# A change to a kernel

A Trainium2 kernel in raw Bass. Each change is traced through the code before it is run; then its result is given, and at the end why.

## The inputs

From the reference program:

~~~python
kernel_name = 'mk_sandwich_d2_jaxref_r8_ab87f9'
~~~

The reference program's inputs, by name, type and shape:

~~~text
L0_attn_hidden_states: float32 [2, 1024, 256]
L0_attn_W_qkv: float32 [256, 6144]
L0_attn_W_ab: float32 [256, 2080]
L0_attn_conv_w: float32 [6144, 4]
L0_attn_A_log: float32 [16]
L0_attn_dt_bias: float32 [16]
L0_attn_o_norm_w: float32 [128]
L0_attn_W_o: float32 [2048, 256]
L0_ffn_gate_w: int32 [1024, 256]
L0_ffn_gate_scale: float32 [1024]
L0_ffn_up_w: int32 [1024, 256]
L0_ffn_up_scale: float32 [1024]
L0_ffn_down_w: int32 [256, 1024]
L0_ffn_down_scale: float32 [256]
L1_attn_W_qkv: float32 [256, 768]
L1_attn_b_qkv: float32 [768]
L1_attn_W_dense: float32 [256, 256]
L1_attn_b_dense: float32 [256]
L1_ffn_w_router: float32 [256, 16]
L1_ffn_we1: float32 [16, 256, 128]
L1_ffn_we3: float32 [16, 256, 128]
L1_ffn_we2: float32 [16, 128, 256]
L1_ffn_ws1: float32 [256, 512]
L1_ffn_ws3: float32 [256, 512]
L1_ffn_ws2: float32 [512, 256]
~~~

## The kernel

This version passes the check below. Parts that the changes do not touch are left out, as marked.

~~~python
from contextlib import ExitStack
import numpy as np
import concourse.bass as bass
from concourse import mybir
F32 = mybir.dt.float32
BF16 = mybir.dt.bfloat16
I32 = mybir.dt.int32
ALU = mybir.AluOpType
ACT = mybir.ActivationFunctionType
AX = mybir.AxisListType
ds = bass.ds
P = 128
B, T, D = 2, 1024, 256
NC = T // P
KD = D // P
LN_EPS = 1e-5
H, DK = 16, 128
HP = H // 2
U = 2 * B
TAPS = 4
HALO = TAPS - 1
CW = P + HALO
# ... lines 23 to 28 stand in the diff
E, EH, TOPK = 16, 128, 4
NSH = 4
NEG = -1e30
class PerSlot:
    def __init__(self, sem, n, lead=1):
        self.sem, self.n, self.lead = sem, n, lead
    def after(self, s):
        return (s + self.lead + 1) * self.n
    def step(self, s, k):
        return (s + self.lead) * self.n + k
    def before(self, s):
        return (s + self.lead) * self.n
class Counter:
    def __init__(self, sem):
        self.sem, self.v = sem, 0
# ... lines 44 to 49 left out
    def sb(self, name, shape, dt=F32, ctx=None):
        return (ctx or self.ctx).enter_context(self.nc.sbuf_tensor(name, shape, dt))
    def sem(self, name, ctx=None):
        x = (ctx or self.ctx).enter_context(self.nc.semaphore(name))
        if ctx is not None:
            self.phase.append(x)
        return x
# ... lines 57 to 63 left out
def residual_and_norm(nc, tools, tag, bank, ident, half, X, Y, put, x_in=None, store=None, loads_ahead=None):
    DEPTH = 4
    AHEAD = 2
    with ExitStack() as ctx:
# ... lines 68 to 90 left out
        with nc.Block() as block:
            @block.sync
            def _(sp):
                if loads_ahead is not None:
                    loads_ahead(sp)
                if x_in is not None:
                    for b in range(B):
                        sp.dma_start(X[:, :, b, :], x_in[b].rearrange("(c p) d -> p c d", p=P)).then_inc(x_loaded, 16)
# ... lines 99 to 104 left out
            def _(dve):
                if x_in is not None:
                    dve.wait_ge(x_loaded, 16 * B)
                if Y:
# ... lines 109 to 114 left out
                    nc.vector.tensor_scalar(rstd[:, :, :, 0], mv[:, :, :, 1], LN_EPS, None, ALU.add).then_inc(y_var, 1)
# ... lines 116 to 132 left out
                nc.vector.tensor_scalar(rstd2[:, :, :, 0], mv2[:, :, :, 1], LN_EPS, None, ALU.add).then_inc(x_var, 1)
# ... lines 134 to 141 left out
            def _(pool):
                if Y:
# ... lines 144 to 147 left out
                    for t in range(NC * B):
                        pool.wait_ge(y_normed, t + 1)
                        nc.gpsimd.tensor_tensor(X[:, t // B, t % B, :], X[:, t // B, t % B, :], yn[:, t // B, t % B, :],
                                                ALU.add).then_inc(x_added, 1)
# ... lines 152 to 158 left out
            def _(pe):
                if put is None:
                    return
                for c in range(NC):
                    for b in range(B):
# ... lines 164 to 167 left out
                        for k in range(KD):
                            last = nc.tensor.transpose(bank[t % DEPTH][:, k * P:(k + 1) * P], normed[:, t % DEPTH, k * P:(k + 1) * P],
                                                       ident[:])
                        last.then_inc(transposed, 1)
            @block.scalar
            def _(act):
                if put is None:
                    return
                for c in range(NC):
                    for b in range(B):
                        t = c * B + b
# ... lines 179 to 185 stand in the diff
        def sem(name):
            return tools.sem("dr_" + name, ctx)
# ... lines 188 to 214 left out
        with nc.Block() as block:
# ... lines 216 to 222 left out
            def _(pe):
# ... lines 224 to 233 left out
                nc.tensor.matmul(bank[1][:, 0:NC * B * H], cumsum_mask[:], gf, start=True, stop=True).then_inc(sums_ready, 1)
                nc.tensor.matmul(bank[2][:, 0:NC * B * H], ones[:], gf, start=True, stop=True).then_inc(sums_ready, 1)
# ... lines 236 to 252 left out
            def _(dve):
# ... lines 254 to 257 left out
                nc.vector.tensor_tensor(z[:], ab[:, :, 0:H], dtb_all, ALU.add).then_inc(abs_steps, 1)
# ... lines 259 to 263 left out
                nc.vector.scalar_tensor_tensor(g_all[:], z[:], 0.0, absz[:], ALU.max, ALU.add).then_inc(g_steps, 1)
# ... lines 265 to 269 left out
                nc.vector.tensor_scalar(beta[:], beta[:], 1.0, None, ALU.add).then_inc(beta_steps, 1)
# ... lines 271 to 320 left out
        Ex = sb("Ex", [P, U, P])
# ... lines 322 to 328 stand in the diff
        QSg = sb("QSg", [P, U, P])
# ... lines 330 to 341 left out
        half_u = half[:, 0:1].broadcast_to([P, 2 * U])
        credited = []
        def per_slot(name, n, first):
            x = PerSlot(sem(name), n, lead=2)
            if first > -2:
                credited.append((x.sem, (first + 2) * n))
            return x
        xc_in = per_slot("xc_in", 1, -2)
        W_ok = per_slot("W_ok", 1, -2)
        W_dma = sem("W_dma")
        projected = per_slot("projected", 6, -2)
        convolved = per_slot("convolved", 6, -2)
# ... lines 354 to 368 left out
        kq_ready = per_slot("kq_ready", 2, -1)
# ... lines 370 to 383 stand in the diff
        gate_projected = per_slot("gate_projected", 1, 0)
# ... lines 385 to 392 left out
        y_ready = per_slot("y_ready", 1, 0)
# ... lines 394 to 405 left out
        out_ready = per_slot("out_ready", 1, 0)
# ... lines 407 to 412 stand in the diff
            return v[:, :, :, 0, :], v[:, :, :, 1, :]
        with nc.Block() as block:
            @block.gpsimd
            def _(pool):
                for t in (QK, Vn, Xm, AM, Ktok, w, rq):
                    nc.gpsimd.memset(t[:, 1], 0.0)
# ... lines 419 to 425 stand in the diff
            def _(sp):
# ... lines 427 to 432 stand in the diff
                def load_pair(hp):
                    for k in range(KD):
                        for kind, t in enumerate(KINDS):
                            sp.dma_start(Wp[:, k, kind, :, :], A_qkv[k * P:(k + 1) * P, ds(t * H * DK + hp * 2 * DK, 2 * DK)]
                                         .rearrange("p (h n) -> p h n", h=2)).then_inc(W_dma, 16)
# ... lines 438 to 468 stand in the diff
                    pool.sem_inc(settles, 1)
                def stage_x(s, c):
                    pool.wait_ge(projected.sem, projected.before(s))
                    settled()
# ... lines 473 to 475 left out
                def stage_gate(s, c):
                    pool.wait_ge(gate_projected.sem, gate_projected.before(s))
                    settled()
# ... lines 479 to 481 left out
                def stage_back(s):
# ... lines 483 to 485 left out
                    settled()
                    nc.gpsimd.tensor_copy(vecB[:], vecB_all[:, ds(s, 1), :, :].rearrange("p a v u -> p (a v) u")
                                          ).then_inc(vecB_in.sem, 1)
                def stage_front(s):
                    pool.wait_ge(exp_ready.sem, exp_ready.before(s))
                    pool.wait_ge(decay_ready.sem, decay_ready.before(s))
# ... lines 492 to 501 stand in the diff
                    pool.wait_ge(v_scaled.sem, v_scaled.before(s))
                    nc.gpsimd.tensor_tensor(nk[:], ss[:, 0:U], rs[:, 0:U], ALU.mult).then_inc(nk_ready.sem, 1)
                    nc.gpsimd.tensor_tensor(rk2[:], rs[:, 0:U], rs[:, 0:U], ALU.mult).then_inc(rk2_ready.sem, 1)
                    pool.wait_ge(rk2_ready.sem, rk2_ready.after(s))
                    pool.wait_ge(am_ready.sem, am_ready.before(s))
                    pool.wait_ge(vecF_in.sem, vecF_in.after(s))
                    nc.gpsimd.tensor_tensor(negc[:], rk2[:], vecF[:, 0, :], ALU.mult).then_inc(c_ready.sem, 1)
                def weights(s, par):
                    pool.wait_ge(exp_ready.sem, exp_ready.after(s))
# ... lines 511 to 527 stand in the diff
                    settled()
                    nc.gpsimd.tensor_copy(rq[:, par], rs[:, U:2 * U]).then_inc(rq_kept.sem, 1)
                def out_factors(s, par):
# ... lines 531 to 537 left out
                    settled()
                    nc.gpsimd.tensor_scalar(f3[:], f2[:], 1.0 / DK, LN_EPS * DK, ALU.mult, ALU.add).then_inc(f_steps.sem, 1)
                    pool.wait_ge(f_steps.sem, f_steps.step(s, 3))
                    nc.gpsimd.tensor_tensor(f4[:], f3[:], half_u[:, 0:U], ALU.pow).then_inc(f_steps.sem, 1)
                    pool.wait_ge(f_steps.sem, f_steps.step(s, 4))
                    nc.gpsimd.tensor_tensor(f[:], f4[:], rq[:, par], ALU.mult).then_inc(f_steps.sem, 1)
# ... lines 544 to 552 stand in the diff
                        for par in range(2):
                            c = cc * 2 + par
                            s = q * NC + c
                            other = 1 - par
                            stage_back(s)
# ... lines 558 to 567 stand in the diff
            @block.scalar
            def _(act):
# ... lines 570 to 574 left out
                def qkv_to_silu(s, par):
                    act.wait_ge(convolved.sem, convolved.before(s))
# ... lines 577 to 600 left out
                def copy_y(s):
                    act.wait_ge(y_ready.sem, y_ready.after(s))
# ... lines 603 to 620 left out
                    nc.scalar.activation(ZT[:], bank[7][:].rearrange("p (u n) -> p u n", u=U), ACT.Copy,
                                         scale=onorm[:, 0:1]).then_inc(zt_copied.sem, 1)
# ... lines 623 to 629 stand in the diff
                        if l < LEVELS - 1:
                            nc.scalar.activation(t1, b[:, 128:256].rearrange("p (u m n) -> p u m n", u=2, n=n), ACT.Copy)
                        nc.scalar.activation(x2, b[:, 256:384].rearrange("p (u m n) -> p u m n", u=2, n=n), ACT.Copy
                                             ).then_inc(tx_copied.sem, 1)
# ... lines 634 to 636 left out
                with act.Fori(0, HP) as q:
                    with act.Fori(0, NC // 2) as cc:
                        for par in range(2):
                            s = q * NC + cc * 2 + par
                            other = 1 - par
# ... lines 642 to 653 stand in the diff
                            copy_level(s, par, 5)
                            copy_zt(s)
                            copy_level(s, par, 6)
# ... lines 657 to 664 left out
            def _(dve):
                def convolve(s, i):
                    kind, hh = i // 2, i % 2
                    dve.wait_ge(projected.sem, projected.step(s, i + 1))
                    if i == 0:
                        dve.wait_ge(W_ok.sem, W_ok.after(s))
# ... lines 671 to 675 left out
                    nc.vector.tensor_scalar(out, src[:, :, 0:P], cw[:, hh, kind, 0:1], None, ALU.mult).then_inc(taps.sem, 1)
                    for j in range(1, TAPS):
# ... lines 678 to 680 left out
                        ins.then_inc((taps if j < TAPS - 1 else convolved).sem, 1)
                def right_sides(s, par):
# ... lines 683 to 685 left out
                    for u in range(U):
                        nc.vector.scalar_tensor_tensor(RHS[:, u, :], bank[5][:, u * P:(u + 1) * P], vecB[:, 0, u:u + 1],
                                                       Vn[:, par, u, :], ALU.mult, ALU.add).then_inc(rhs_ready.sem, 1)
# ... lines 689 to 693 left out
                def update_state(s):
                    dve.wait_ge(su_ready.sem, su_ready.after(s))
                    for u in range(U):
                        last = nc.vector.scalar_tensor_tensor(S[:, u, :], S[:, u, :], vecB[:, 2, u:u + 1],
                                                              bank[5][:, u * P:(u + 1) * P], ALU.mult, ALU.subtract)
                    last.then_inc(s_updated.sem, 1)
# ... lines 700 to 709 left out
                def add_out(s, acc):
                    dve.wait_ge(out_ready.sem, out_ready.after(s))
                    nc.vector.tensor_tensor(acc, acc, bank[7][:], ALU.add).then_inc(out_added.sem, 1)
                def copy_norms(s):
                    dve.wait_ge(ss_ready.sem, ss_ready.after(s))
                    dve.wait_ge(nk_ready.sem, nk_ready.before(s))
                    nc.vector.tensor_scalar(ss[:], bank[1][:, 0:2 * U], L2_EPS, None, ALU.add).then_inc(ss_copied.sem, 1)
                def scale_v(s, par):
                    dve.wait_ge(v_turned.sem, v_turned.after(s))
                    dve.wait_ge(nk_ready.sem, nk_ready.after(s))
                    nc.vector.tensor_tensor(Vn[:, par], bank[4][:].rearrange("p (u n) -> p u n", u=U),
                                            nk[:].rearrange("p (u a) -> p u a", a=1).broadcast_to([P, U, P]),
                                            ALU.mult).then_inc(v_scaled.sem, 1)
                def make_am(s, par):
# ... lines 724 to 726 left out
                    for u in range(U):
                        dve.wait_ge(kq_ready.sem, kq_ready.step(s, u // 2 + 1))
                        o = (u % 2) * 2 * P
                        nc.vector.scalar_tensor_tensor(
                            AM[:, par, u, :, :], bank[5 + u // 2][:, o:o + 2 * P].rearrange("p (a n) -> p a n", a=2),
                            negc[:, u:u + 1], Ex[:, u:u + 1, :].broadcast_to([P, 2, P]),
                            ALU.mult, ALU.mult).then_inc(am_ready.sem, 1)
# ... lines 734 to 748 stand in the diff
                for i in range(6):
                    convolve(-2, i)
                copy_norms(-1)
                scale_v(-1, 0)
# ... lines 753 to 755 left out
                with dve.Fori(0, HP) as q:
                    with dve.Fori(0, NC // 2) as cc:
                        for par in range(2):
# ... lines 759 to 784 stand in the diff
                right_sides(s, 1)
                weigh_y(s, 1)
                update_state(s)
# ... lines 788 to 791 left out
            def _(pe):
                def project(s, i):
                    kind, hh = i // 2, i % 2
                    if i == 0:
                        pe.wait_ge(W_ok.sem, W_ok.after(s))
                        pe.wait_ge(xc_in.sem, xc_in.after(s))
                        pe.wait_ge(exp_ready.sem, exp_ready.after(s))
                    elif i == 1:
                        pe.wait_ge(ss_copied.sem, ss_copied.after(s))
                    else:
                        pe.wait_ge(convolved.sem, convolved.step(s, i - 1))
                    for k in range(KD):
                        last = nc.tensor.matmul(bank[i % 2][:, 0:B * CW].rearrange("p (b n) -> p b n", b=B),
                                                Wp[:, k, kind, hh, :], xc[:, k, :, :], start=(k == 0), stop=(k == KD - 1))
                    last.then_inc(projected.sem, 1)
# ... lines 807 to 820 left out
                def sum_decays(s):
                    pe.wait_ge(vecF_in.sem, vecF_in.after(s))
                    pe.wait_ge(convolved.sem, convolved.before(s))
# ... lines 824 to 828 left out
                def turn_k(s, par):
                    pe.wait_ge(qk_silu.sem, qk_silu.after(s))
                    pe.wait_ge(out_added.sem, out_added.before(s))
                    for u in range(U):
                        last = nc.tensor.transpose(bank[7][:, u * P:(u + 1) * P], QK[:, par, 0, u, :], ident[:])
                    last.then_inc(k_turned.sem, 1)
# ... lines 835 to 856 left out
                def meet_state(s, par):
                    pe.wait_ge(am_ready.sem, am_ready.before(s))
# ... lines 859 to 861 left out
                def solve(s, par):
                    pe.wait_ge(rhs_ready.sem, rhs_ready.after(s))
                    pe.wait_ge(tx_copied.sem, tx_copied.before(s))
                    each_unit(bank[5], lambda u: Xm[:, par, u, :], lambda u: RHS[:, u, :]).then_inc(y_ready.sem, 1)
                def apply_y(s, par):
                    pe.wait_ge(y_copied.sem, y_copied.after(s))
                    pe.wait_ge(qs_scaled.sem, qs_scaled.after(s))
                    each_unit(bank[6], lambda u: AM[:, par, u, 1, :], lambda u: Y[:, u, :]).then_inc(my_ready.sem, 1)
                    pe.wait_ge(yw_ready.sem, yw_ready.after(s))
                    each_unit(bank[5], lambda u: Ktok[:, par, u, :], lambda u: Yw[:, u, :]).then_inc(su_ready.sem, 1)
                def turn_z(s, k_copies):
                    pe.wait_ge(k_copied.sem, k_copies)
                    pe.wait_ge(z_scaled.sem, z_scaled.after(s))
                    for u in range(U):
                        last = nc.tensor.transpose(bank[7][:, u * P:(u + 1) * P], Zf[:, u, :], ident[:])
                    last.then_inc(z_turned.sem, 1)
                def output(s):
                    pe.wait_ge(zt_copied.sem, zt_copied.after(s))
                    pe.wait_ge(Wo_ok.sem, Wo_ok.after(s))
                    for b in range(B):
                        for hh in range(2):
# ... lines 883 to 902 stand in the diff
                                                    AM[:, par, 2 * gi + u, 0, :], t1[:, u], start=True, stop=True)
# ... lines 904 to 922 stand in the diff
                sum_decays(-1)
                turn_k(-1, 0)
# ... lines 925 to 927 left out
                for i in range(6):
                    project(-1, i)
                with pe.Fori(0, HP) as q:
                    with pe.Fori(0, NC // 2) as cc:
                        for par in range(2):
# ... lines 933 to 958 stand in the diff
                            project(s, 4)
                            multiply_at(s, par, 6)
                            output(s)
                            multiply_tx(s, par, 6)
                            project(s, 5)
# ... lines 964 to 989 left out
def int_ffn(nc, tools, bank, XT, Yt, weights):
    IT = FI // P
    NB = NC * B // 4
    with ExitStack() as ctx:
        def sb(name, shape, dt=F32):
            return tools.sb("ff_" + name, shape, dt, ctx)
        def sem(name):
            return tools.sem("ff_" + name)
# ... lines 998 to 1006 left out
        y_ready = PerSlot(sem("y_ready"), 4)
# ... lines 1008 to 1012 left out
        with nc.Block() as block:
            @block.sync
            def _(sp):
                for x in (g_silu, h_ready, y_ready, y_scaled, gu_ready):
                    sp.sem_inc(x.sem, x.n)
        with nc.Block() as block:
            @block.tensor
            def _(pe):
                pe.wait_ge(w_made, 2)
                with pe.Fori(0, NB) as n:
# ... lines 1023 to 1032 left out
                    for j in range(4):
# ... lines 1034 to 1037 left out
                        last.then_inc(y_ready.sem, 1)
# ... lines 1039 to 1047 left out
            def _(dve):
                for i in range(3):
                    dve.wait_ge(w_loaded[i], 16)
                    nc.vector.tensor_scalar(Wf[:, i, :], Wi[:, i, :], -128.0, None, ALU.add).then_inc(w_made, 1)
                dve.wait_ge(scales_loaded, 48)
                with dve.Fori(0, NB) as n:
                    for i in range(IT):
                        dve.wait_ge(g_silu.sem, g_silu.step(n, i + 1))
                        if i == 0:
                            dve.wait_ge(y_ready.sem, y_ready.before(n))
# ... lines 1058 to 1085 left out
def attention(nc, tools, PS, bank, ident16, causal16, diag16, XT, Yt, weights):
    NB = NC * B // 4
    with ExitStack() as ctx:
        def sb(name, shape, dt=F32):
            return tools.sb("at_" + name, shape, dt, ctx)
        def sem(name):
            return tools.sem("at_" + name)
# ... lines 1093 to 1191 left out
        TERMS = ((0, 0), (0, 1), (1, 0), (1, 1), (0, 2), (2, 0))
        MR = 3
        ROWS = MR + len(TERMS) * AD
        units = [(hh, b) for hh in range(2) for b in range(B)]
        NU = len(units)
# ... lines 1197 to 1214 left out
        LOADS = 1 + 2 * len(TERMS)
# ... lines 1216 to 1241 left out
        with nc.Block() as block:
            @block.sync
            def _(sp):
# ... lines 1245 to 1251 left out
                for h in range(AH):
# ... lines 1253 to 1257 left out
                    for n, parts in enumerate(TERMS):
                        at = MR + n * AD
# ... lines 1260 to 1278 left out
            def _(pe):
# ... lines 1280 to 1320 left out
                def pv(s, u, kt):
# ... lines 1322 to 1324 left out
                    for n, (k, i, tiles) in enumerate(pieces):
# ... lines 1326 to 1328 left out
                        at = first[kt] + i - kt
# ... lines 1330 to 1337 left out
                with pe.Fori(0, AH // 2) as g:
                    for u in range(NU):
                        s = g * NU + u
                        nu = (u + 1) % NU
                        loads = (g + 1 + (u + 1) // NU) * 16 * LOADS
# ... lines 1343 to 1354 left out
            def _(act):
                def exps(s):
                    for n, (kt, i, tiles) in enumerate(pieces):
                        act.wait_ge(scored_t.sem, scored_t.step(s, n + 1))
                        at = first[kt] + i - kt
# ... lines 1360 to 1426 left out
class ExpertWeights:
    NE = NSH + E
# ... lines 1429 to 1445 left out
def experts(nc, tools, bank, ident, XT, Yt, weights):
    NB = NC * B // 4
    NE = NSH + E
    NTL = NC * B
    with ExitStack() as ctx:
        def sb(name, shape, dt=F32):
            return tools.sb("ex_" + name, shape, dt, ctx)
        def sem(name):
            return tools.sem("ex_" + name)
# ... lines 1455 to 1493 left out
                    def step(n, ins):
                        ins.then_inc(steps, 1)
                        dve.wait_ge(steps, n)
# ... lines 1497 to 1528 left out
        y_ready = PerSlot(sem("y_ready"), NE)
# ... lines 1530 to 1537 left out
        with nc.Block() as block:
            @block.tensor
            def _(pe):
# ... lines 1541 to 1547 left out
                def down(n, e):
# ... lines 1549 to 1556 left out
                    last.then_inc(y_ready.sem, 1)
# ... lines 1558 to 1572 left out
            def _(dve):
                def gated(n, e):
                    dve.wait_ge(silu.sem, silu.step(n, e + 1))
                    dve.wait_ge(y_ready.sem, y_ready.step(n, e - 1))
                    nc.vector.tensor_tensor(gT[:, e % 2, :], bank[2 + e % 2][:], sg[:, e % 2, :], ALU.mult).then_inc(g_ready.sem, 1)
                def add(n, e):
                    dve.wait_ge(y_ready.sem, y_ready.step(n, e + 1))
                    if e < NSH - 1:
                        dve.sem_inc(y_added.sem, 1)
# ... lines 1582 to 1597 left out
def two_layers(nc, A, out):
    with ExitStack() as ctx:
        tools = Tools(nc, ctx)
        PS = ctx.enter_context(nc.psum_tensor("PS", [P, 8, 512], F32))
        bank = [PS[:, i, :] for i in range(8)]
        X = tools.sb("X", [P, NC, B, D])
        Yt = tools.sb("Yt", [P, NC, B, D])
        ident = tools.sb("ident", [P, P])
        cumsum_mask = tools.sb("cumsum_mask", [P, P])
        level0 = tools.sb("level0", [P, P])
        level0_t = tools.sb("level0_t", [P, P])
        level_masks = tools.sb("level_masks", [P, LEVELS - 1, 64])
        causal = tools.sb("causal", [P, U * P])
        causal16 = tools.sb("causal16", [P, U * P], BF16)
        diag16 = tools.sb("diag16", [P, P], BF16)
        ident16 = tools.sb("ident16", [P, P], BF16)
        ones = tools.sb("ones", [P, P])
        half = tools.sb("half", [P, 1])
        consts_loaded = tools.sem("consts_loaded")
        consts_made = tools.sem("consts_made")
        with nc.Block() as block:
            @block.sync
            def _(sp):
                at = 0
                for t, n in ((ident, P), (cumsum_mask, P), (level0, P), (level0_t, P), (level_masks, 64 * (LEVELS - 1)), (causal, U * P)):
                    dst = t[:].rearrange("p a n -> p (a n)") if t is level_masks else t[:]
                    sp.dma_start(dst, A["masks"][:, at:at + n]).then_inc(consts_loaded, 16)
# ... lines 1625 to 1633 left out
            def _(pool):
# ... lines 1635 to 1637 left out
                nc.gpsimd.affine_select(out=diag16[:], in_=diag16[:], compare_op=ALU.is_ge, fill=NEG, base=0,
                                        pattern=[[-1, P]], channel_multiplier=1)
        with ExitStack() as c1:
# ... lines 1641 to 1643 left out
            residual_and_norm(nc, tools, "n0", bank, ident, half, X, None, put_chunks, x_in=A["x"])
            with nc.Block() as block:
                @block.gpsimd
                def _(pool):
# ... lines 1648 to 1650 left out
                    nc.gpsimd.tensor_copy(rows[:, 1:NC, :, 0:HALO], rows[:, 0:NC - 1, :, P:CW])
# ... lines 1652 to 1658 stand in the diff
            XT = tools.sb("XT", [P, KD, NC * B * P], F32, c1)
# ... lines 1660 to 1664 left out
            with ExitStack() as c3:
                ffn_weights = FfnWeights(tools, c3, A["gate_w"], A["gate_s"], A["up_w"], A["up_s"], A["down_w"], A["down_s"])
                residual_and_norm(nc, tools, "n1", bank, ident, half, X, rotated, put_tokens, loads_ahead=ffn_weights.load)
                int_ffn(nc, tools, bank, XT, Yt, ffn_weights)
            with ExitStack() as c3:
                attention_weights = AttentionWeights(tools, c3, A["at_wq"], A["at_bq"], A["at_cs"], A["at_wv"], A["at_bv"],
                                                     A["L1_W_dense"], A["L1_b_dense"])
                residual_and_norm(nc, tools, "n2", bank, ident, half, X, plain, put_tokens, loads_ahead=attention_weights.load)
                attention(nc, tools, PS, bank, ident16, causal16, diag16, XT, Yt, attention_weights)
            with ExitStack() as c3:
                expert_weights = ExpertWeights(tools, c3, A["w_router"], A["tri"], A["w1"], A["w3"], A["w2"])
                residual_and_norm(nc, tools, "n3", bank, ident, half, X, plain, put_tokens, loads_ahead=expert_weights.load)
                experts(nc, tools, bank, ident, XT, Yt, expert_weights)
            residual_and_norm(nc, tools, "n4", bank, ident, half, X, plain, None, store=out)
def constants():
# ... lines 1680 to 1682 left out
    level0 = (r == c) | ((r // 2 == c // 2) & (r > c))
# ... lines 1684 to 1738 left out
~~~

## The check

Each version is built for the chip and then run in the instruction-level simulator with its race detector on. The run must end, and the outputs must be finite and agree with the reference within bounds. A version can fail by a data race, a semaphore race, a deadlock, NaN or inf, wrong values, a read of memory that it has not written, or a refusal by the build. The simulator fills memory that was never written with NaN and refuses most reads of bytes that still belong to an earlier tile.

## Change 1, to the kernel above

~~~diff
--- before.py
+++ after.py
@@ -23,6 +23,9 @@
 L2_EPS = 1e-6
 KINDS = (1, 0, 2)
 LEVELS = 7
+BLK = 16
+FIRST = 4
+SOLVED = LEVELS - FIRST
 SLOTS = HP * NC
 FI = 1024
 AH, AD = 16, 16
@@ -179,7 +182,7 @@
                         act.wait_ge(transposed, t + 1)
                         put(act, c, b, bank[t % DEPTH][:, 0:KD * P].rearrange("p (k n) -> p k n", k=KD)).then_inc(laid, 1)
 def delta_rule(nc, tools, bank, cst, X, Xc, Acc, A_qkv, A_ab, A_conv, A_alog, A_dt, A_onorm, A_wo):
-    ident, half, cumsum_mask, ones, ident16, causal16, level0, level0_t, level_masks = cst
+    ident, half, cumsum_mask, ones, ident16, causal16, level_masks = cst
     with ExitStack() as ctx:
         def sb(name, shape, dt=F32):
             return tools.sb("dr_" + name, shape, dt, ctx)
@@ -322,7 +325,11 @@
         AM = sb("AM", [P, 2, U, 2, P])
         Tm = sb("Tm", [P, U, P])
         Xm = sb("Xm", [P, 2, U, P])
-        Lv = sb("Lv", [P, LEVELS - 1, U, P])
+        Lv = sb("Lv", [P, SOLVED, U, P])
+        Db = sb("Db", [P // BLK * U, BLK, BLK])
+        Dt = sb("Dt", [P // BLK * U, BLK, BLK])
+        Dm = sb("Dm", [P // BLK * U, BLK * BLK // 4])
+        zeros = sb("zeros", [P, U, P])
         RHS = sb("RHS", [P, U, P])
         Y = sb("Y", [P, U, P])
         Yw = sb("Yw", [P, U, P])
@@ -370,14 +377,19 @@
         decay_ready = per_slot("decay_ready", 1, -1)
         exp_ready = per_slot("exp_ready", 1, -1)
         am_ready = per_slot("am_ready", U, -1)
-        diag_filled = per_slot("diag_filled", 1, -1)
-        x0_ready = per_slot("x0_ready", 1, -1)
+        base_steps = per_slot("base_steps", 2 * (BLK - 2), 0)
+        base_done = per_slot("base_done", 2, 0)
+        diag_filled = per_slot("diag_filled", 1, 0)
+        x_out = per_slot("x_out", 32 * (P // BLK), 0)
+        x_in = per_slot("x_in", 32, 0)
+        am_out = per_slot("am_out", 16 * (P // BLK), -1)
+        am_in = per_slot("am_in", 16, -1)
         w_ready = per_slot("w_ready", 1, -1)
         rq_kept = per_slot("rq_kept", 1, -1)
-        at_ready = per_slot("at_ready", 2 * LEVELS, 0)
-        masked = per_slot("masked", 2 * LEVELS, 0)
-        tx_ready = per_slot("tx_ready", 2 * (LEVELS - 1), 0)
-        tx_copied = per_slot("tx_copied", 2 * (LEVELS - 1), 0)
+        at_ready = per_slot("at_ready", 2 * SOLVED, 0)
+        masked = per_slot("masked", 2 * SOLVED, 0)
+        tx_ready = per_slot("tx_ready", 2 * SOLVED, 0)
+        tx_copied = per_slot("tx_copied", 2 * SOLVED, 0)
         xg_in = per_slot("xg_in", 1, 0)
         Wg_dma = sem("Wg_dma")
         Wg_ok = per_slot("Wg_ok", 1, 0)
@@ -407,6 +419,10 @@
         out_added = per_slot("out_added", 1, 0)
         cleared = sem("cleared")
         settles = sem("settles")
+        images_cleared = sem("images_cleared")
+        A_blocks = nc.dram_tensor("dr_blocks", (P // BLK, U, BLK, BLK), F32, kind="Internal").ap()
+        A_x = nc.dram_tensor("dr_x", (P, U, P), F32, kind="Internal").ap()
+        A_t = nc.dram_tensor("dr_t", (P, U, P), F32, kind="Internal").ap()
         grp = lambda t, gi: t[:, 2 * gi:2 * gi + 2]
         def halves(ap, n):
             v = ap.rearrange("p u (m two n) -> p u m two n", two=2, n=n)
@@ -419,7 +435,8 @@
                 for t in (S, vecB):
                     nc.gpsimd.memset(t[:], 0.0)
                 nc.gpsimd.memset(Acc[:], 0.0)
-                for l in range(LEVELS - 1):
+                nc.gpsimd.memset(zeros[:], 0.0)
+                for l in range(SOLVED):
                     nc.gpsimd.tensor_copy(Lv[:, l, :, :], ident[:].rearrange("p (a n) -> p a n", a=1).broadcast_to([P, U, P]))
                 nc.gpsimd.memset(Wo[:], 0.0).then_inc(cleared, 1)
             @block.sync
@@ -427,6 +444,10 @@
                 for x, v in credited:
                     sp.sem_inc(x, v)
                 sp.sem_inc(Wo_ok.sem, 1)
+                sp.wait_ge(cleared, 1)
+                sp.dma_start(A_x, zeros[:]).then_inc(images_cleared, 16)
+                sp.dma_start(A_t, zeros[:]).then_inc(images_cleared, 16)
+                sp.wait_ge(images_cleared, 32)
         with nc.Block() as block:
             @block.sync
             def _(sp):
@@ -438,31 +459,65 @@
                     for kind, t in enumerate(KINDS):
                         for hh in range(2):
                             sp.dma_start(cw[:, hh, kind, :], A_conv[ds(t * H * DK + (hp * 2 + hh) * DK, DK), :]).then_inc(W_dma, 16)
-                def load_gate_and_out(q):
+                def load_gate(q):
                     sp.wait_ge(gate_projected.sem, gate_projected.before(q * NC))
                     for k in range(KD):
                         sp.dma_start(Wg[:, k, :, :], A_ab[k * P:(k + 1) * P, ds(2 * H + q * 2 * DK, 2 * DK)]
                                      .rearrange("p (h n) -> p h n", h=2)).then_inc(Wg_dma, 16)
                     sp.wait_ge(Wg_dma, (q + 1) * 16 * KD)
                     sp.sem_inc(Wg_ok.sem, NC)
+                def load_out(q):
                     sp.wait_ge(out_ready.sem, out_ready.after(q * NC))
                     sp.dma_start(Wo[:], A_wo[ds(q * 2 * DK, 2 * DK), :].rearrange("(h p) n -> p h n", p=P)).then_inc(Wo_dma, 16)
                     sp.wait_ge(Wo_dma, (q + 1) * 16)
                     sp.sem_inc(Wo_ok.sem, NC)
+                def diagonal(t, k):
+                    at = slice(k * BLK, (k + 1) * BLK)
+                    return t[at, :, at]
+                def blocks_out(s, other):
+                    sp.wait_ge(am_ready.sem, am_ready.after(s))
+                    sp.wait_ge(am_in.sem, am_in.before(s))
+                    for k in range(P // BLK):
+                        sp.dma_start(A_blocks[k].rearrange("u p j -> p u j"), diagonal(AM[:, other, :, 0, :], k)).then_inc(am_out.sem, 16)
+                    sp.wait_ge(am_out.sem, am_out.after(s))
+                    sp.wait_ge(x_out.sem, x_out.after(s))
+                    sp.dma_start(Db[:].rearrange("b p j -> b (p j)"), A_blocks.rearrange("k u p j -> (k u) (p j)")).then_inc(am_in.sem, 16)
+                def blocks_in(s, par):
+                    sp.wait_ge(base_done.sem, base_done.after(s))
+                    sp.wait_ge(x_in.sem, x_in.before(s))
+                    for k in range(P // BLK):
+                        sp.dma_start(diagonal(A_x, k).rearrange("p u j -> u p j"), Db[k * U:(k + 1) * U, :, :]).then_inc(x_out.sem, 16)
+                        sp.dma_start(diagonal(A_t, k).rearrange("p u j -> u p j"), Dt[k * U:(k + 1) * U, :, :]).then_inc(x_out.sem, 16)
+                    sp.wait_ge(x_out.sem, x_out.after(s))
+                    sp.wait_ge(y_ready.sem, y_ready.before(s))
+                    sp.wait_ge(tx_copied.sem, tx_copied.before(s))
+                    sp.dma_start(Xm[:, par], A_x).then_inc(x_in.sem, 16)
+                    sp.dma_start(Tm[:], A_t).then_inc(x_in.sem, 16)
                 LOADS = 3 * KD + 6
                 load_pair(0)
                 sp.wait_ge(W_dma, 16 * LOADS)
                 sp.sem_inc(W_ok.sem, NC)
+                blocks_out(-1, 0)
+                def pair_of_heads(q, loads):
+                    for c in range(NC):
+                        s = q * NC + c
+                        if c == 0:
+                            load_gate(q)
+                        if c == 1:
+                            load_out(q)
+                        if loads and c == NC - 2:
+                            sp.wait_ge(W_dma, (q + 2) * 16 * LOADS)
+                            sp.sem_inc(W_ok.sem, NC)
+                        blocks_in(s, c % 2)
+                        blocks_out(s, 1 - c % 2)
+                        if loads and c == NC - 3:
+                            sp.wait_ge(projected.sem, projected.after(s))
+                            sp.wait_ge(convolved.sem, convolved.after(s))
+                            load_pair(q + 1)
                 with sp.Fori(0, HP - 1) as q:
-                    load_gate_and_out(q)
-                    last = q * NC + NC - 3
-                    sp.wait_ge(projected.sem, projected.after(last))
-                    sp.wait_ge(convolved.sem, convolved.after(last))
-                    load_pair(q + 1)
-                    sp.wait_ge(W_dma, (q + 2) * 16 * LOADS)
-                    sp.sem_inc(W_ok.sem, NC)
+                    pair_of_heads(q, True)
                 sp.sem_inc(W_ok.sem, 2)
-                load_gate_and_out(HP - 1)
+                pair_of_heads(HP - 1, False)
             @block.gpsimd
             def _(pool):
                 def settled():
@@ -492,10 +547,36 @@
                     settled()
                     nc.gpsimd.tensor_copy(vecF[:], vecF_all[:, ds(s + 1, 1), :, :].rearrange("p a v u -> p (a v) u")
                                           ).then_inc(vecF_in.sem, 1)
-                def norms(s, par):
+                def squares(s, par):
                     pool.wait_ge(qk_silu.sem, qk_silu.after(s))
                     pool.wait_ge(ss_ready.sem, ss_ready.before(s))
                     nc.gpsimd.tensor_tensor(QKsq[:], QK[:, par], QK[:, par], ALU.mult).then_inc(qk_squared.sem, 1)
+                def base_case(s):
+                    pool.wait_ge(am_in.sem, am_in.before(s))
+                    pool.wait_ge(x_out.sem, x_out.before(s))
+                    for k in range(1, BLK - 1):
+                        n = BLK - 1 - k
+                        prod = Dm[:, 0:k * n].rearrange("p (i j) -> p i j", j=n)
+                        if k > 1:
+                            pool.wait_ge(base_steps.sem, base_steps.step(s, 2 * (k - 1)))
+                        nc.gpsimd.tensor_tensor(prod, Db[:, 0:k, k:k + 1].broadcast_to([P // BLK * U, k, n]),
+                                                Db[:, k:k + 1, k + 1:].broadcast_to([P // BLK * U, k, n]),
+                                                ALU.mult).then_inc(base_steps.sem, 1)
+                        pool.wait_ge(base_steps.sem, base_steps.step(s, 2 * k - 1))
+                        nc.gpsimd.tensor_tensor(Db[:, 0:k, k + 1:], Db[:, 0:k, k + 1:], prod, ALU.add).then_inc(base_steps.sem, 1)
+                    pool.wait_ge(base_steps.sem, base_steps.after(s))
+                    settled()
+                    nc.gpsimd.memset(Db[:].rearrange("p i j -> p (i j)")[:, 0:BLK * BLK:BLK + 1], 1.0).then_inc(base_done.sem, 1)
+                    pool.wait_ge(base_done.sem, base_done.step(s, 1))
+                    settled()
+                    nc.gpsimd.tensor_copy(Dt[:], Db[:].rearrange("p i j -> p j i")).then_inc(base_done.sem, 1)
+                def unit_diagonal(s, par):
+                    pool.wait_ge(am_out.sem, am_out.before(s))
+                    settled()
+                    nc.gpsimd.affine_select(out=AM[:, par, :, 0, :], in_=AM[:, par, :, 0, :], compare_op=ALU.not_equal, fill=1.0,
+                                            base=0, pattern=[[0, U], [-1, P]], channel_multiplier=1
+                                            ).then_inc(diag_filled.sem, 1)
+                def norms(s):
                     pool.wait_ge(ss_copied.sem, ss_copied.after(s))
                     nc.gpsimd.tensor_tensor(rs[:], ss[:], half_u, ALU.pow).then_inc(rs_ready.sem, 1)
                     pool.wait_ge(rs_ready.sem, rs_ready.after(s))
@@ -511,17 +592,6 @@
                     pool.wait_ge(c_ready.sem, c_ready.after(s))
                     pool.wait_ge(yw_ready.sem, yw_ready.after(s))
                     nc.gpsimd.tensor_tensor(w[:, par], Ex[:, :, P - 1], negc[:], ALU.mult).then_inc(w_ready.sem, 1)
-                def starts(s, par):
-                    pool.wait_ge(am_ready.sem, am_ready.after(s))
-                    settled()
-                    nc.gpsimd.affine_select(out=AM[:, par, :, 0, :], in_=AM[:, par, :, 0, :], compare_op=ALU.not_equal, fill=1.0,
-                                            base=0, pattern=[[0, U], [-1, P]], channel_multiplier=1
-                                            ).then_inc(diag_filled.sem, 1)
-                    pool.wait_ge(diag_filled.sem, diag_filled.after(s))
-                    pool.wait_ge(y_ready.sem, y_ready.after(s))
-                    nc.gpsimd.tensor_tensor(Xm[:, par], AM[:, par, :, 0, :],
-                                            level0_t[:].rearrange("p (a n) -> p a n", a=1).broadcast_to([P, U, P]),
-                                            ALU.mult).then_inc(x0_ready.sem, 1)
                 def keep_rq(s, par):
                     pool.wait_ge(rs_ready.sem, rs_ready.after(s))
                     pool.wait_ge(f_steps.sem, f_steps.after(s))
@@ -544,9 +614,9 @@
                 stage_x(-2, 0)
                 stage_front(-1)
                 stage_x(-1, 1)
-                norms(-1, 0)
+                squares(-1, 0)
+                norms(-1)
                 weights(-1, 0)
-                starts(-1, 0)
                 keep_rq(-1, 0)
                 with pool.Fori(0, HP) as q:
                     with pool.Fori(0, NC // 2) as cc:
@@ -558,10 +628,12 @@
                             stage_front(s)
                             stage_x(s, c + 2)
                             stage_gate(s, c)
-                            norms(s, other)
+                            squares(s, other)
+                            base_case(s)
+                            unit_diagonal(s, par)
+                            norms(s)
                             weights(s, other)
                             out_factors(s, other)
-                            starts(s, other)
                             keep_rq(s, other)
                 stage_back(SLOTS)
                 out_factors(SLOTS, 1)
@@ -623,7 +695,7 @@
                 def copy_level(s, par, l):
                     n = 1 << l
                     for gi in range(2):
-                        act.wait_ge(tx_ready.sem, tx_ready.step(s, 2 * (l - 1) + gi + 1))
+                        act.wait_ge(tx_ready.sem, tx_ready.step(s, 2 * (l - FIRST) + gi + 1))
                         b = bank[2 + gi]
                         t1, _ = halves(grp(Tm, gi), n)
                         _, x2 = halves(grp(Xm[:, par], gi), n)
@@ -642,12 +714,9 @@
                             gate_to_silu(s)
                             qkv_to_silu(s, other)
                             scale_qs(s)
-                            copy_level(s, par, 1)
                             copy_y(s)
                             exp_decays(s)
-                            copy_level(s, par, 2)
                             copy_k(s, other)
-                            copy_level(s, par, 3)
                             square_z(s)
                             copy_level(s, par, 4)
                             scale_z(s)
@@ -734,15 +803,10 @@
                 def mask_level(s, l):
                     n = 1 << l
                     for gi in range(2):
-                        dve.wait_ge(at_ready.sem, at_ready.step(s, 2 * l + gi + 1))
+                        dve.wait_ge(at_ready.sem, at_ready.step(s, 2 * (l - FIRST) + gi + 1))
                         b = bank[2 + gi]
-                        if l == 0:
-                            nc.vector.tensor_tensor(grp(Tm, gi), b[:, 0:2 * P].rearrange("p (u n) -> p u n", u=2),
-                                                    level0[:].rearrange("p (a n) -> p a n", a=1).broadcast_to([P, 2, P]),
-                                                    ALU.mult).then_inc(masked.sem, 1)
-                            continue
                         for u in range(2):
-                            l1, _ = halves(Lv[:, l - 1, 2 * gi + u:2 * gi + u + 1, :], n)
+                            l1, _ = halves(Lv[:, l - FIRST, 2 * gi + u:2 * gi + u + 1, :], n)
                             last = nc.vector.tensor_tensor(l1[:, 0], b[:, u * 64:(u + 1) * 64].rearrange("p (m n) -> p m n", n=n),
                                                            level_masks[:, l - 1, :].rearrange("p (m n) -> p m n", n=n), ALU.mult)
                         last.then_inc(masked.sem, 1)
@@ -759,26 +823,22 @@
                             c = cc * 2 + par
                             s = q * NC + c
                             other = 1 - par
-                            mask_level(s, 0)
                             right_sides(s, other)
-                            mask_level(s, 1)
                             weigh_y(s, other)
-                            mask_level(s, 2)
+                            update_state(s)
                             copy_norms(s)
-                            update_state(s)
                             sum_o(s)
                             gate_o(s)
-                            mask_level(s, 3)
-                            scale_v(s, other)
                             convolve(s, 0)
                             convolve(s, 1)
+                            scale_v(s, other)
                             mask_level(s, 4)
                             make_am(s, other)
                             convolve(s, 2)
                             mask_level(s, 5)
                             convolve(s, 3)
+                            mask_level(s, 6)
                             convolve(s, 4)
-                            mask_level(s, 6)
                             convolve(s, 5)
                             add_out(s, Acc[:, ds(c, 1), :, :].rearrange("p a b d -> p (a b d)"))
                 s = SLOTS
@@ -883,20 +943,15 @@
                             last = nc.tensor.matmul(bank[7][:, b * D:(b + 1) * D], ZT[:, 2 * b + hh, :], Wo[:, hh, :],
                                                     start=(b == 0 and hh == 0), stop=(hh == 1), skip_group_check=True)
                     last.then_inc(out_ready.sem, 1)
-                def turn_a(s, par):
-                    pe.wait_ge(diag_filled.sem, diag_filled.before(s))
-                    pe.wait_ge(tx_copied.sem, tx_copied.before(s))
-                    for gi in range(2):
-                        for u in range(2):
-                            last = nc.tensor.transpose(bank[2 + gi][:, u * P:(u + 1) * P], AM[:, par, 2 * gi + u, 0, :], ident[:])
-                        last.then_inc(at_ready.sem, 1)
                 def multiply_at(s, par, l):
                     n = 1 << l
                     for gi in range(2):
-                        if l == 1:
-                            pe.wait_ge(masked.sem, masked.step(s, gi + 1))
+                        if l == FIRST:
+                            pe.wait_ge(x_in.sem, x_in.after(s))
+                            pe.wait_ge(diag_filled.sem, diag_filled.after(s))
+                            pe.wait_ge(tx_copied.sem, tx_copied.before(s))
                         else:
-                            pe.wait_ge(tx_copied.sem, tx_copied.step(s, 2 * (l - 2) + gi + 1))
+                            pe.wait_ge(tx_copied.sem, tx_copied.step(s, 2 * (l - FIRST - 1) + gi + 1))
                         t1, _ = halves(grp(Tm, gi), n)
                         for u in range(2):
                             last = nc.tensor.matmul(bank[2 + gi][:, u * 64:(u + 1) * 64].rearrange("p (m n) -> p m n", n=n),
@@ -904,19 +959,17 @@
                         last.then_inc(at_ready.sem, 1)
                 def multiply_tx(s, par, l):
                     n = 1 << l
-                    if l == 1:
-                        pe.wait_ge(x0_ready.sem, x0_ready.before(s))
                     for gi in range(2):
                         b = bank[2 + gi]
-                        pe.wait_ge(masked.sem, masked.step(s, 2 * l + gi + 1))
+                        pe.wait_ge(masked.sem, masked.step(s, 2 * (l - FIRST) + gi + 1))
                         _, x2 = halves(grp(Xm[:, par], gi), n)
-                        l1, _ = halves(grp(Lv[:, l - 1], gi), n)
+                        l1, _ = halves(grp(Lv[:, l - FIRST], gi), n)
                         for u in range(2):
                             if l < LEVELS - 1:
                                 nc.tensor.matmul(b[:, 128 + u * 64:128 + (u + 1) * 64].rearrange("p (m n) -> p m n", n=n),
                                                  Xm[:, par, 2 * gi + u, :], l1[:, u], start=True, stop=True)
                             last = nc.tensor.matmul(b[:, 256 + u * 64:256 + (u + 1) * 64].rearrange("p (m n) -> p m n", n=n),
-                                                    Lv[:, l - 1, 2 * gi + u, :], x2[:, u], start=True, stop=True)
+                                                    Lv[:, l - FIRST, 2 * gi + u, :], x2[:, u], start=True, stop=True)
                         last.then_inc(tx_ready.sem, 1)
                 for i in range(6):
                     project(-2, i)
@@ -933,26 +986,19 @@
                             s = q * NC + cc * 2 + par
                             other = 1 - par
                             meet_state(s, other)
-                            turn_a(s, par)
                             sum_decays(s)
-                            multiply_at(s, par, 1)
+                            turn_k(s, other)
                             solve(s, other)
-                            turn_k(s, other)
-                            multiply_tx(s, par, 1)
                             turn_v(s)
-                            multiply_at(s, par, 2)
                             apply_y(s, other)
                             sum_squares(s)
-                            multiply_tx(s, par, 2)
                             project(s, 0)
-                            multiply_at(s, par, 3)
                             project(s, 1)
-                            multiply_tx(s, par, 3)
                             multiply_kq(s, other)
+                            project(s, 2)
                             multiply_at(s, par, 4)
-                            project(s, 2)
+                            project(s, 3)
                             multiply_tx(s, par, 4)
-                            project(s, 3)
                             multiply_at(s, par, 5)
                             turn_z(s, k_copied.after(s))
                             multiply_tx(s, par, 5)
@@ -1652,7 +1698,7 @@
                     nc.gpsimd.tensor_copy(rows[:, NC, :, HALO:CW], rows[:, 0, :, HALO:CW])
                     nc.gpsimd.tensor_copy(rows[:, NC + 1, :, HALO:CW], rows[:, 1, :, HALO:CW])
                     nc.gpsimd.tensor_copy(rows[:, NC + 1, :, 0:HALO], rows[:, 0, :, P:CW])
-            cst = (ident, half, cumsum_mask, ones, ident16, causal16, level0, level0_t, level_masks)
+            cst = (ident, half, cumsum_mask, ones, ident16, causal16, level_masks)
             delta_rule(nc, tools, bank, cst, X, Xc, Yt, A["L0_W_qkv"], A["L0_W_ab"], A["conv_w"], A["A_log"], A["dt_bias"],
                        A["o_norm_w"], A["L0_W_o"])
         with ExitStack() as c1:
~~~

### Trace

1. Hunks in order.
 - Constants BLK=16, FIRST=4, SOLVED=3. `level0` and `level0_t` leave `cst`.
 - Lv shrinks to 3 levels. Db, Dt, Dm (32 partitions) and `zeros` are added.
 - Semaphores base_steps, base_done, x_out, x_in, am_out and am_in are new; x0_ready goes.
 - DRAM images A_blocks, A_x and A_t are added and zeroed or filled by SP.
 - SP gets `blocks_out`, `blocks_in` and `pair_of_heads`.
 - Pool gets `base_case` and `unit_diagonal`; `starts` goes.
 - ACT loses `copy_level` 1 to 3; DVE loses masks 0 to 3.
 - PE loses `turn_a` and levels 1 to 3, and is reordered.

2. Space. Lv loses 3·4·128·4 = 6144 bytes. Added are 2048 (zeros) + 1024 + 1024 + 256 = 4352. The total falls.

3. Do the shapes agree? AM diagonal [16, 4, 16] meets A_blocks[k] as `p u j`. Db is [32, 256] against `(k u) (p j)`. A_x diagonal as `u p j` is [4,16,16], against Db[4k:4k+4]. Partitions sit in dim 0 on each SBUF side, as the Trainium skill's DMA page requires. Dm needs k(15-k), at most 56 of 64. The diagonal slice 0:256:17 gives 16 elements. All fit.

4. Is the base case the right inverse? The old start was the unit diagonal plus AM in pairs, so X = (I-N)^-1 with N upper. At k=1: Db[0,2:] += Db[0,1]·Db[1,2:]. At k=7: rows 0..6 gain column 7 times row 7, and row 7 is still original because only steps k'>7 change it. At k=14: n=1, column 15. The diagonal is never read and is then set to 1. Dt is the transpose, matching Tm. Zero blocks of A_x and A_t reset the rest of Xm and Tm. The values hold.

5. Counts with lead 2. base_steps 2·14 = 28 matches k=1..14. x_out 8·2·16 = 256; credit 512 = after(-1), which `blocks_out(-1,0)` waits. am_out 128: credit 128, after(-1)=256. am_in credit 16, before(-1)=16, before(0)=32. x_in 32 for two DMAs. at_ready, masked and tx have 6 each, for levels 4, 5, 6 times two groups. Every intermediate step index of at_ready, masked and tx lies in 1..6.

6. Can SP deadlock? Slot 0: load_gate, then blocks_in(0) after base_done(0); Pool needs only am_in(-1) and qk_silu(0). PE then reaches multiply_at 4. blocks_out(0) needs make_am(0), after mask 4. At c=1, load_out needs out_ready(0), which needs only x_in(0). At c=5, load_pair follows projected(5) and convolved(5). W_ok is 8, enough through slot 5; c=6 adds 8 before blocks_in(6). At the end 8+56+2 = 66 = after(63). No cycle.

7. PE against DVE: project 2 needs convolve 0, and multiply_kq precedes it. mask 4 follows multiply_at 4, which needs no later DVE work. project 4 needs convolve 2, before mask 5. mask 6 needs project 4 and multiply_at 6. project 5 needs convolve 3, ahead of mask 6. Closed.

8. Xm[:,par] is overwritten by DMA in slot s. Its last reader is solve(s-1), covered by `y_ready.before(s)`. Tm is covered by `tx_copied.before(s)`. Db reload waits x_out.after(s), and Dt rewrite waits x_out.before(s). A_blocks rewrite waits am_in.before(s). The AM diagonal fill waits am_out.before(s), and PE waits diag_filled.after(s). These close for middle slots.

9. Banks 2 and 3: multiply_at 4 waits tx_copied.before(s); later levels wait per group; multiply_tx waits masked. No two engines are left on one bank by these lines.

10. Which orders went with the removed levels? `copy_k(s, other)` fills Ktok[:,other], while `apply_y(s, other)` reads `Ktok[:, par, u, :]` with that same index. Before, ACT ran `copy_level(s, par, 2)` first, which waited tx_ready; PE produced that after apply_y and sum_squares. Now ACT runs copy_y(s), exp_decays(s), copy_k(s, other), and turn_k is issued before solve. y_ready comes before apply_y, and apply_y's Ktok half still waits yw_ready. Of the printed waits, none on ACT between copy_y and copy_k follows su_ready. The body of copy_k is left out, so an explicit su_ready wait would close this. It remains open.

11. Does exp_decays(s) lose its order after weights(s-1), which went through x0_ready? Pool does weights before out_factors, and scale_z on ACT consumes f by its name; its wait is left out. The make_am reader is covered through meet_state's am_ready.before and then y_ready.

12. Last trip, s=63: `blocks_out(63, 0)` ends with the DMA `Db <- A_blocks`, incrementing am_in. Its waits would be am_in.before(64), in base_case(64) or blocks_out(64). Neither is called: SP ends with pair_of_heads(HP-1, False), and Pool's tail calls stage_back(SLOTS) and out_factors(SLOTS,1). So nothing waits for am_in.after(63). The Trainium skill's DMA page gives only the completion semaphore as proof that data has landed; the issuing sequencer passing on is not enough.

13. What follows that dangling write? Db belongs to delta_rule's ExitStack, so its bytes are released, and later phases (XT, the weights, norm buffers) may take them. The am_in semaphore also joins `tools.phase`, whose handling is left out; if cleared there, the clear is unordered too. Whether the block's end waits for outstanding DMAs is not printed.

14. First-block zeroing: `cleared` is on the last Pool memset, SP waits it, and images_cleared reaches 32 before the block ends. Closed.

15. Weighing: arithmetic, counts and the wait graph hold. Two orders lack a printed line: Ktok overwritten while apply_y reads it, met from the first slots if copy_k has no wait of its own, and the final Db load with no waiter. Both would show as unordered accesses to SBUF; a clear of am_in would be the semaphore form. The forecast leans to a data race, with real room for a pass if the left-out lines order them.

Verdict before the run: it fails with a data race (chance of passing: 45 in 100).

### Result

The version failed with a semaphore race.

~~~text
SemaphoreRace: SP (I-3225) clears semaphore 161:dr_am_in from 1056 to 0 but is not ordered after these increments of it, which may then land after it:
  SP (I-1390) (incremented it to 1056)
~~~

## Trying a fix

Step 12 found it. The 1056 is `am_in.after(63)` = (63 + 2 + 1) * 16, reached by the load of `Db` in `blocks_out(63, 0)`, which nothing awaits before the clear. SP needs that wait after its last slot; the other new DMA counts have final waiters.

~~~diff
--- before.py
+++ after.py
@@ -519,4 +519,5 @@
                 sp.sem_inc(W_ok.sem, 2)
                 pair_of_heads(HP - 1, False)
+                sp.wait_ge(am_in.sem, am_in.after(SLOTS - 1))
             @block.gpsimd
             def _(pool):
~~~

SP passes the new wait only at 1056, so the last load of `Db` and its increments come before the clear and before the bytes of `Db` are released. The count is credit 32 plus 64 loads of 16 and is reached without any later slot, so no deadlock arises. The order of `copy_k` against `apply_y` rests on left-out lines, but the run reached the clear after the loops, which speaks for it. Wrong values remain a smaller risk. Chance of passing: 86 in 100.

The patched version passed the check.

The run confirms that the added wait for `am_in.after(SLOTS - 1)` removes the semaphore race, and that no second failure of the check stood behind it; the patched version was not run on a chip. It cures the fault and gives up only overlap of the last load with the block's end. That load stays unused; skipping the last `blocks_out` call is another place. "credit 32" is wrong: the credit is 16, plus 65 loads of 16.

## Why change 1 failed

The deciding rule is the checker's: a clear must be ordered after every increment made to its semaphore before it is used again. The largest count that the failing version waits for is 65 · 16 = 1040, in `blocks_out(63, 0)` and Pool's `base_case(63)`. Before the change no DMA took part here: Pool's `starts` built `Xm` from `AM`. By the Trainium skill's DMA page, only the full completion count proves that data landed. Much work follows the load, so whether a chip would show a late increment is unclear.

The trace in hindsight. Steps 12 and 13 reached the real place, and step 13 even named the clear of `am_in`. Step 15 then ranked it wrongly: it merged two suspicions under "a data race" and made the semaphore form an alternative.

The `Db` write clashes only if a later phase touches those bytes. The clear is likely for every semaphore that `self.phase.append(x)` records, though the lines that do it are left out. Setting the final count against the largest wait shows on every schedule that the last increment has no waiter, which makes 45 per cent too high. Step 13 also left open whether the block's end waits for the DMA. The message shows that nothing orders that increment before the clear.

Step 10's `Ktok` suspicion was the weaker support for a data race. The patched version leaves `copy_k(s, other)` and `apply_y(s, other)` where they were and passes, so the checker finds no race there.

To carry over. When a change adds a DMA in a software-pipelined loop, compare its semaphore's final value with the largest value any wait asks for; if the last increment has no waiter, nothing else orders it before the clear, and the semaphore is cleared at the end of the phase, forecast a semaphore race.
